# A change to a kernel

A Trainium2 kernel in raw Bass. Each change is traced through the code before it is run; then its result is given, and at the end why.

## The inputs

From the reference program:

~~~python
kernel_name = 'mk_gnn_resnorm_d1_gnn_r8_b42399'
_drawn_inputs = setup_inputs
def setup_inputs(seed: int=0):
    np.random.seed(seed)
    _w = jnp.asarray
    def _rec_inputs():
        import jax
        import jax.numpy as jnp
        _gk = jax.random.key(seed)
        x = -0.000202 + 1 * jax.random.normal(jax.random.fold_in(_gk, 1), (12500, 128), jnp.float32)
        _s = jax.random.randint(jax.random.fold_in(_gk, 2), (200000,), 0, 12500, jnp.int32)
        _d = jax.random.randint(jax.random.fold_in(_gk, 3), (200000,), 0, 12500, jnp.int32)
        _loop = jnp.arange(12500, dtype=jnp.int32)
        src = jnp.concatenate([_s, _d, _loop])
        dst = jnp.concatenate([_d, _s, _loop])
        _o = jnp.argsort(dst, stable=True)
        src = src[_o]
        dst = dst[_o]
        return (x, src, dst)
    x, src, dst = _rec_inputs()
    def _L0_gnn_setup():
        import jax, jax.numpy as jnp
        import numpy as np
        N_NODES = 6250
        N_EDGES = 100000
        IN_FEAT = 128
        OUT_FEAT = 128
        key = jax.random.key(seed)
        ks = jax.random.split(key, 9)
        s = 1.0 / np.sqrt(IN_FEAT)
        return {'x': jax.random.normal(ks[0], (N_NODES, IN_FEAT), dtype=jnp.float32), 'src': jax.random.randint(ks[1], (N_EDGES,), 0, N_NODES), 'dst': jax.random.randint(ks[2], (N_EDGES,), 0, N_NODES), 'W1': jax.random.uniform(ks[3], (IN_FEAT, OUT_FEAT), jnp.float32, -s, s), 'b1': jax.random.uniform(ks[4], (OUT_FEAT,), jnp.float32, -s, s), 'W2': jax.random.uniform(ks[5], (OUT_FEAT, 1), jnp.float32, -s, s), 'b2': jax.random.uniform(ks[6], (1,), jnp.float32, -s, s), 'W4': jax.random.uniform(ks[7], (IN_FEAT, OUT_FEAT), jnp.float32, -s, s), 'b4': jax.random.uniform(ks[8], (OUT_FEAT,), jnp.float32, -s, s)}
    _L0_gnn_all = _L0_gnn_setup()
    _L0_gnn_in = {k: v for k, v in _L0_gnn_all.items() if k in ('W1', 'b1', 'W2', 'b2', 'W4', 'b4')}
    del _L0_gnn_all
    return {'x': x, 'src': src, 'dst': dst, 'L0_gnn_W1': _L0_gnn_in['W1'], 'L0_gnn_b1': _L0_gnn_in['b1'], 'L0_gnn_W2': _L0_gnn_in['W2'], 'L0_gnn_b2': _L0_gnn_in['b2'], 'L0_gnn_W4': _L0_gnn_in['W4'], 'L0_gnn_b4': _L0_gnn_in['b4']}
def setup_inputs(seed=0):
    import zlib
    import numpy as np
    out = dict(_drawn_inputs(seed))
    spreads = {}
    factors = {'L0_gnn_b1': 26.638}
    for name, (base, spread) in spreads.items():
        noise = np.random.default_rng([zlib.crc32(name.encode()), seed]).standard_normal(out[name].shape)
        drawn = base * np.exp(spread * noise) if base else spread * noise
        out[name] = jnp.asarray(drawn.astype(out[name].dtype))
    for name, factor in factors.items():
        out[name] = (out[name] * factor).astype(out[name].dtype)
    return out
~~~

## The kernel

This version passes the check below. Parts that the changes do not touch are left out, as marked.

~~~python
import concourse.bass as bass
from concourse import mybir
from contextlib import ExitStack
FP32 = mybir.dt.float32
BF16 = mybir.dt.bfloat16
I32 = mybir.dt.int32
ALU = mybir.AluOpType
ACT = mybir.ActivationFunctionType
AX = mybir.AxisListType
P = 128
F = 128
EPS = 1e-5
ROUND = 12582912.0
BT = 7
NB = 4
K = BT * NB
CHUNK = K * P
BATCH = BT * P
NEAR = 42
WK = 3 * NEAR
SW = F + 2
RB = 6
SB = 3
SLOTS = 4
DB = 2
HELD = 21
EVERY = 5
EARLY = 3
FULL = CHUNK + 102
PART = CHUNK - BATCH + 76
BITS = 7
FIELD = 256
NONE = FIELD - 1
HELD_ROW = 96
ROWS_AT = HELD - 5
SRC_AT = ROWS_AT - 5
PACE = {10: 12, 13: 18, 16: 24}
PAIRS = (BT + 1) // 2
# ... lines 39 to 45 stand in the diff
class Sizes:
    def __init__(self, nodes, edges):
        self.nodes, self.edges = nodes, edges
        self.starts = [0]
        while edges - self.starts[-1] >= self.length(len(self.starts) - 1):
            self.starts.append(self.starts[-1] + self.length(len(self.starts) - 1))
        self.chunks = len(self.starts) - 1
        self.batches = self.chunks * NB
        self.left = edges - self.starts[-1]
        assert 0 < self.left <= 2 * P
        self.tail_tiles = -(-self.left // P)
        self.held_chunks = [c for c in range(self.chunks) if self.is_held(c)]
        assert len(self.held_chunks) == HELD
        others = [c for c in range(self.chunks) if not self.is_held(c)]
        self.tail_row = len(others)
        assert self.tail_row < HELD_ROW
# ... lines 62 to 64 left out
        self.tiles = self.rows * K
# ... lines 66 to 69 left out
        self.tp = max(n for n in range(1, P + 1) if nodes % (n * GT) == 0)
        self.each = nodes // self.tp
        self.groups = self.each // GT
        self.held = [c * NB for c in self.held_chunks]
        assert min(b - a for a, b in zip([0] + self.held, self.held)) >= PAIRS * STEPS and self.groups > 16
# ... lines 75 to 78 left out
    def length(c):
        return BATCH + PART if Sizes.is_held(c) else FULL
class Chain:
    def __init__(self, eng, sem, before):
        self.eng, self.sem, self.count = eng, sem, before
    def __call__(self, ins):
        ins.then_inc(self.sem, 1)
        self.count = self.count + 1
        self.eng.wait_ge(self.sem, self.count)
# ... lines 88 to 90 left out
def build(nc, x, src, dst, W1, b1, W2, b2, W4, b4, x_cols, x_turned, held_src, src_rows, dst_rows_in, firsts, out):
    z = Sizes(x.shape[0], src.shape[0])
    with ExitStack() as ctx:
        def sb(name, shape, dt=FP32):
            return ctx.enter_context(nc.sbuf_tensor(name, shape, dt))
        def ps(name, shape, dt=FP32):
            return ctx.enter_context(nc.psum_tensor(name, shape, dt))
        def sem(name):
            return ctx.enter_context(nc.semaphore(name))
# ... lines 100 to 103 left out
        rel_of = nc.dram_tensor("rel_of", (z.rows, CHUNK), BF16, kind="Internal").ap()
        near_of = nc.dram_tensor("near_of", (z.rows, NB), FP32, kind="Internal").ap()
# ... lines 106 to 119 left out
        before = sb("before", [P, P])
        lists = sb("lists", [P, z.tiles + z.tiles // 2], I32)
        src_at = lists[:, 0:z.tiles]
        rel = lists[:, z.tiles:z.tiles + z.tiles // 2].bitcast(BF16)
        held_at = sb("held_at", [P, HELD * BT], I32)
        near_all = sb("near_all", [P, z.rows * NB])
        near_row = sb("near_row", [P, z.rows * NB], I32)
        neg_ids = sb("neg_ids", [P, z.rows * NB])
        base_i = sb("base_i", [P, z.chunks], I32)
        base_f = sb("base_f", [P, z.chunks])
        step = sb("step", [P, z.chunks])
        first_i = sb("first_i", [P, z.chunks], I32)
        row_base = sb("row_base", [P, 1])
        row_first = sb("row_first", [P, 1])
        row_gap = sb("row_gap", [P, 1])
        row_end = sb("row_end", [P, 1])
        row_cap = sb("row_cap", [P, 1])
        row_last = sb("row_last", [P, 1])
        is_tail = sb("is_tail", [P, 1])
        end_at = sb("end_at", [P, 3])
        near_lin = sb("near_lin", [P, NB])
        last_lin = sb("last_lin", [P, NB])
        held_ends = sb("held_ends", [P, 2])
# ... lines 143 to 148 stand in the diff
        gath = arena[:, :].rearrange("p (t f) -> p t f", f=2 * F)
        held_x = sb("held_x", [P, HELD * BT, F])
        held_u = sb("held_u", [P, BT, F])
        held_xT = sb("held_xT", [P, 2, P])
        dst_rows = sb("dst_rows", [P, 2, DB * BATCH], BF16)
        parts = sb("parts", [P, 2 * NB, F], BF16)
        away = sb("away", [P, 2, BATCH], BF16)
        hot_ne = sb("hot_ne", [P, 2, BATCH], BF16)
        edge_rows = sb("edge_rows", [P, SB * BT * (P + SW)])
        hot_en = edge_rows[:, 0:SB * BT * P].rearrange("p (s t n) -> p s t n", s=SB, t=BT)
        diff = sb("diff", [P, BT, F])
        logit = sb("logit", [P, 2, BT])
        scaled_x = edge_rows[:, SB * BT * P:].rearrange("p (s t f) -> p s t f", s=SB, t=BT)
        window = sb("window", [P, 3, F])
        winT = sb("winT", [P, 2, P])
# ... lines 164 to 168 left out
        sums = sb("sums", [P, SW])
# ... lines 170 to 176 left out
        bits = sb("bits", [P, 1], I32)
        square = sb("square", [P, 1])
        rstd = sb("rstd", [P, 1])
        yout = sb("yout", [P, 2, F])
        spare_row = sb("spare_row", [P, 1])
        flag_f = sb("flag_f", [P, 1])
        flag = sb("flag", [P, 1], I32)
        taken = [0]
        def in_arena(n):
            lo = taken[0]
            taken[0] = lo + n
            assert taken[0] <= RB * BT * 2 * F
            return arena[:, lo:lo + n]
        loops_out = in_arena(FULL).bitcast(I32)
        group_cols = in_arena(COLS * GT * z.tp).rearrange("p (s t n) -> p s t n", s=COLS, t=GT)
        group_u = in_arena(STAGES * GT * F).rearrange("p (s t f) -> p s t f", s=STAGES, t=GT)
# ... lines 193 to 203 stand in the diff
        g_src = in_arena(1).bitcast(I32)
        g_dst = in_arena(1).bitcast(I32)
        g_xs = in_arena(F)
        g_xd = in_arena(F)
        g_theta = in_arena(F)
        g_thetaT = in_arena(P)
        g_hidden = in_arena(P)
        g_wgt = in_arena(1)
        g_dst_f = in_arena(1)
        g_same = in_arena(P)
        g_earlier = in_arena(P)
        g_dup = in_arena(1)
        g_shift = in_arena(1)
        g_to_f = in_arena(1)
        g_to = in_arena(1).bitcast(I32)
        g_terms = in_arena(F + 1)
        g_rows = in_arena(F + 1)
        g_acc = in_arena(F + 1)
        g_x = in_arena(F)
# ... lines 223 to 229 stand in the diff
        ps_hid = ps("ps_hid", [P, 512])
        ps_col = ps_log[:, P:2 * P]
        turns = [ps_sum, ps_win]
        def ps_sums(c):
            return turns[c % 2][:, 0:SW]
# ... lines 235 to 242 stand in the diff
            lo = (g % 2) * BT
            return ps_log[:, lo:lo + tiles_of(g)]
        const_in = sem("const_in")
        w_in = sem("w_in")
        iota_done = sem("iota_done")
        const_chain = sem("const_chain")
        const_done = sem("const_done")
        held_src_in = sems("held_src_in", 2)
        rows_in = sem("rows_in")
        first_in = sem("first_in")
        base_chain = sem("base_chain")
        base_ready = sem("base_ready")
        rows_link = sem("rows_link")
        rows_read = sem("rows_read")
        near_lin_ready = sem("near_lin_ready")
        near_of_out = sem("near_of_out")
        near_in = sem("near_in")
# ... lines 260 to 266 stand in the diff
        lists_ready = sem("lists_ready")
        group_in = sems("group_in", COLS)
        turned = sem("turned")
        turn_copied = sem("turn_copied")
        table_out = sems("table_out", STAGES)
        window_in = sems("window_in", 3)
        win_ready = sem("win_ready")
        own_ready = sem("own_ready")
        win_read = sem("win_read")
        high_ready = sem("high_ready")
        rest_ready = sem("rest_ready")
        mid_ready = sem("mid_ready")
        low_ready = sem("low_ready")
        parts_out = sems("parts_out", 2)
        parts_in = sems("parts_in", 2 * NB)
# ... lines 282 to 335 left out
        def chunk_of(g):
            return min(g // NB, last_chunk)
        def chunk_and_place(g):
            return chunk_of(g), g - chunk_of(g) * NB
        def row_and_place(g):
            return (z.tail_row, 0) if g == z.batches else (z.row[g // NB], g % NB)
        def near_no(g):
            r, j = row_and_place(g)
            return r * NB + j
# ... lines 345 to 347 left out
        def end_of(c):
            return all_batches if c == last_chunk else (c + 1) * NB
# ... lines 350 to 353 left out
        place = {g: n for n, g in enumerate(ringed)}
        def slot_of(g):
            return (place[g] % RB) * BT
        def landed(g):
            return 16 * (BT * (place[g] // RB) + tiles_of(g))
        def held_step(g):
            for h, at in enumerate(z.held):
                n = g - (z.held[h - 1] + 1 if h else 0)
                if g < at:
# ... lines 363 to 370 left out
        R, W = z.rows, FULL
        held_rows = slice(HELD_ROW, HELD_ROW + HELD)
        def place_bases(dve):
            v = nc.vector
            link = Chain(dve, base_chain, 0)
# ... lines 376 to 380 left out
            link(v.tensor_tensor(step[:, 1:c], base_f[:, 0:c - 1], base_f[:, 1:c], ALU.subtract))
        def place_rows(dve):
            v = nc.vector
            link = Chain(dve, rows_link, 0)
            v.memset(extremes[:, :], 0.0)
            v.memset(none[:, :], NONE)
            v.tensor_scalar(is_tail[:, :], row_no[:, :], float(z.tail_row), None, ALU.is_equal)
            link(v.tensor_scalar(row_end[:, :], row_no[:, :], float(HELD_ROW), float(BATCH + PART - FULL),
                                 ALU.is_ge, ALU.mult))
            link(v.tensor_scalar(row_end[:, :], row_end[:, :], float(FULL), None, ALU.add))
            link(v.scalar_tensor_tensor(row_end[:, :], is_tail[:, :], float(z.left - FULL), row_end[:, :],
                                        ALU.mult, ALU.add))
            v.tensor_scalar(row_cap[:, :], is_tail[:, :], float(z.tail_tiles * P - CHUNK), float(CHUNK),
                            ALU.mult, ALU.add)
            link(v.tensor_scalar(row_last[:, :], is_tail[:, :], P - 1.0, None, ALU.add))
            dve.wait_ge(rows_in, 16 * 2)
# ... lines 397 to 409 stand in the diff
                                   ALU.add, ALU.subtract)
            link(v.tensor_scalar(held_field[held_rows, :], row_dst[held_rows, 0:BATCH], row_base[held_rows, :], None,
# ... lines 412 to 437 stand in the diff
            dve.wait_ge(near_lin_ready, 1)
            for n, at in enumerate((0, P, CHUNK - P)):
                v.tensor_scalar(end_at[0:R, n:n + 1], row_end[0:R, :], float(at), None, ALU.subtract)
            link(v.tensor_copy(last_lin[0:R, NB - 1:NB], extremes[0:R, 5:6]))
            for n in range(3):
                at = v.tensor_scalar(beyond[0:R, n, :], ps_col[0:R, :], end_at[0:R, n:n + 1], None, ALU.is_ge)
            link(at)
# ... lines 445 to 455 stand in the diff
            to = src_at.rearrange("p (r t) -> p t r", t=K)
            for n in range(TURNS):
                dve.wait_ge(lists_turned, n + 1)
                v.tensor_copy(to[:, n * GT:(n + 1) * GT, :],
                              ps_turn[n % 4][:, 0:GT * R].rearrange("p (t r) -> p t r", t=GT))\
# ... lines 461 to 471 stand in the diff
            v.tensor_scalar(near_row[:, :], near_all[:, :], 3.0, None, ALU.mult).then_inc(near_ready, 1)
            v.tensor_scalar(neg_ids[:, :], near_all[:, :], node_no[:, :], -1.0, ALU.add, ALU.mult)\
                .then_inc(near_ready, 1)
        def in_table(a, k):
            return a.rearrange("(p i) f -> p i f", i=z.each)[:, k * GT:(k + 1) * GT, :]
        def load_group(sp, k):
            s = k % COLS
            sp.dma_start(group_cols[:, s, :, :], x_turned[:, k * GT:(k + 1) * GT, :]).then_inc(group_in[s], 16)
        def copy_x(sp, k):
            each = z.nodes // z.groups
            sp.dma_start(table[k * each:(k + 1) * each, F:2 * F], x[k * each:(k + 1) * each, :]).then_inc(x_copied, 16)
        def project_group(pe, k):
            s, bank = k % COLS, ps_group[k % BANKS]
            pe.wait_ge(group_in[s], 16 * (k // COLS + 1))
            wait(pe, turn_copied, k - BANKS + 1)
            for t in range(GT):
                last = nc.tensor.matmul(bank[0:z.tp, t, :], group_cols[:, s, t, :], w14[:, 0:F],
                                        start=True, stop=True)
            last.then_inc(turned, 1)
        def copy_group(act, k):
# ... lines 492 to 495 left out
            nc.scalar.copy(group_u[0:z.tp, s, :, :], ps_group[k % BANKS][0:z.tp, :, :]).then_inc(turn_copied, 1)
            act.wait_ge(turn_copied, k + 1)
            act.dma_start(in_table(table, k)[:, :, 0:F], group_u[0:z.tp, s, :, :]).then_inc(table_out[s], 16)
        def turn_held(pe, h, q):
            pe.wait_ge(held_in, 16 * BT * HELD)
            wait(pe, held_u_copied, h * PAIRS + q)
            for t, e in enumerate(pair(q)):
                last = nc.tensor.transpose(ps_hid[:, t * P:(t + 1) * P], held_x[:, h * BT + e, :], ident[:, :])
            last.then_inc(heldT_ready, 1)
        def copy_heldT(act, h, q):
# ... lines 506 to 508 left out
            nc.scalar.copy(held_xT[:, 0:n, :], ps_hid[:, 0:n * P].rearrange("p (t e) -> p t e", e=P))\
                .then_inc(heldT_copied, 1)
        def project_held(pe, h, q):
            pe.wait_ge(heldT_copied, h * PAIRS + q + 1)
            for t, e in enumerate(pair(q)):
                last = nc.tensor.matmul(ps_hid[:, (2 + t) * P:(3 + t) * P], held_xT[:, t, :], w14[:, 0:F],
                                        start=True, stop=True)
            last.then_inc(held_u_ready, 1)
        def copy_held(act, h, q):
# ... lines 518 to 521 left out
            nc.scalar.copy(held_u[:, 2 * q:2 * q + n, :],
                           ps_hid[:, 2 * P:(2 + n) * P].rearrange("p (t f) -> p t f", f=F)).then_inc(held_u_copied, 1)
        def clamped(of, lo, hi, most):
            return nc.values_load_multi_w_load_instructions(
                of[0:1, lo:hi], engines=[mybir.EngineType.SP], min_val=0, max_val=most,
                skip_runtime_bounds_check_because="place_bases clamps it to this range")[1]
        def load_parts(sp, g, row):
            buf = g % (2 * NB)
            sp.dma_start(parts[0:WK, buf, :], parts_of[chunk_of(g) % SLOTS, bass.ds(row, WK), :])\
                .then_inc(parts_in[buf], 16)
        def store_parts(sp, c):
# ... lines 533 to 543 left out
            lo, hi = c * NB, end_of(c)
            rows = clamped(near_row, near_no(lo), near_no(lo) + NB, 3 * (P - NEAR))
            if c == last_chunk:
                rows = rows + clamped(near_row, near_no(z.batches), near_no(z.batches) + 1, 3 * (P - NEAR))
            for g in range(lo, hi):
                load_parts(sp, g, rows[g - lo])
# ... lines 550 to 560 left out
        def windows_sync(sp):
# ... lines 562 to 570 left out
            sp.dma_start(row_src[0:z.rows, :], src_rows).then_inc(rows_in, 16)
            sp.dma_start(row_dst[0:z.rows, :], dst_rows_in).then_inc(rows_in, 16)
# ... lines 573 to 591 left out
            sp.dma_start(near_of, near_lin[0:z.rows, :]).then_inc(near_of_out, 16)
            sp.wait_ge(near_of_out, 16)
            sp.sem_inc(sp_gate, 1)
            sp.dma_start(near_all[:, :], near_of.rearrange("(a r) j -> a (r j)", a=1).to_broadcast([P, z.rows * NB]))\
                .then_inc(near_in, 16)
            sp.wait_ge(rel_lin_ready, 1)
            sp.sem_inc(sp_gate, 1)
            sp.dma_start(rel_of, rel_lin[0:z.rows, :]).then_inc(rel_of_out, 16)
# ... lines 600 to 610 left out
            sp.sem_inc(sp_gate, 1)
        def windows_gpsimd(pool):
            for h, g in enumerate(z.held):
                if h in (0, EARLY):
                    pool.wait_ge(held_src_in[h // EARLY], 16)
                    pool.sem_inc(pool_gate, 1)
                if h == SRC_AT:
                    pool.wait_ge(rows_read, 1)
                    pool.sem_inc(pool_gate, 1)
                if h in PACE:
                    pool.wait_ge(turned, PACE[h])
                    pool.sem_inc(pool_gate, 1)
                for t in range(BT):
                    ids = bass.IndirectOffsetOnAxis(ap=held_at[:, h * BT + t:h * BT + t + 1], axis=0)
                    nc.gpsimd.indirect_dma_start(held_x[:, h * BT + t, :], None, x, ids).then_inc(held_in, 16)
# ... lines 626 to 632 stand in the diff
                    pool.wait_ge(scaled, ringed[n - RB] + 1)
                    pool.sem_inc(pool_gate, 1)
                if n >= 2:
                    pool.wait_ge(z_ready, ringed[n - 2] + 1)
                for t in range(tiles_of(g)):
                    at = first_tile(g) + t
                    ids = bass.IndirectOffsetOnAxis(ap=src_at[:, at:at + 1], axis=0)
                    nc.gpsimd.indirect_dma_start(gath[:, slot_of(g) + t, :], None, table, ids)\
                        .then_inc(gathered[place[g] % RB], 16)
        def windows_tensor(pe):
            def own_side(g):
                b, buf = g % 2, g % (2 * NB)
                wait(pe, relu_ready, g - 1)
                pe.wait_ge(parts_in[buf], 16 * (g // (2 * NB) + 1))
                pe.wait_ge(hot_ready, g + 1)
                for t in range(tiles_of(g)):
                    last = nc.tensor.matmul(ps_z[b][:, t, :], hot_ne[0:WK, b, t * P:(t + 1) * P],
# ... lines 650 to 655 left out
            def add_up(g):
# ... lines 657 to 662 left out
                for t in range(tiles_of(g)):
                    last = nc.tensor.matmul(ps_sums(c), hot_en[:, b, t, :], scaled_x[:, b, t, :],
# ... lines 665 to 672 left out
            def turn_lists():
                pe.wait_ge(turn_rows_ready, 1)
                for n in range(TURNS):
                    wait(pe, lists_copied, n - 3)
                    for t in range(GT):
                        at = (n * GT + t) * P
                        last = nc.tensor.transpose(ps_turn[n % 4][:, t * R:(t + 1) * R], turn_rows[0:R, at:at + P],
                                                   ident[0:R, 0:R])
# ... lines 681 to 708 left out
        def windows_scalar(act):
            def load_dst_rows(p):
                r, j = row_and_place(p * DB)
                n = sum(tiles_of(g) for g in range(p * DB, min(all_batches, (p + 1) * DB))) * P
                nc.scalar.dma_start(dst_rows[0:WK, p % 2, 0:n],
                                    rel_of[r:r + 1, j * BATCH:j * BATCH + n].to_broadcast([WK, n]))\
                    .then_inc(rows_of_dst_in[p % 2], 16)
            def distance(g):
                b, p, lo = g % 2, g // DB, g % DB * BATCH
# ... lines 718 to 720 left out
                nc.scalar.activation(away[0:WK, b, 0:n], dst_rows[0:WK, p % 2, lo:lo + n], ACT.Abs,
                                     bias=neg_ids[0:WK, near_no(g):near_no(g) + 1]).then_inc(away_ready, 1)
            def one_hot(g):
# ... lines 724 to 727 left out
                nc.scalar.activation(hot_ne[0:WK, b, 0:n], away[0:WK, b, 0:n], ACT.Relu, bias=ones_col[0:WK, :],
                                     scale=-1.0).then_inc(hot_ready, 1)
            def gate(g):
                b, n = g % 2, tiles_of(g)
                wait(act, summed, g + 1 - SB)
                act.wait_ge(logit_ready, g + 1)
                nc.scalar.activation(ps_wgt(g), logit[:, b, 0:n], ACT.Sigmoid, bias=b2_col[:, :])\
                    .then_inc(wgt_ready, 1)
                nc.scalar.activation(scaled_x[:, g % SB, 0:n, F], logit[:, b, 0:n], ACT.Sigmoid, bias=b2_col[:, :])\
                    .then_inc(wgt_col_ready, 1)
            def high(c):
                act.wait_ge(own_ready, c + 1)
                wait(act, parts_out[c % 2], 16 * (c // 2))
                nc.scalar.copy(stage[:, c % 2, 0, :], own[:, :]).then_inc(high_ready, 1)
            def mid(c):
                act.wait_ge(rest_ready, c + 1)
# ... lines 744 to 755 stand in the diff
                distance(g)
                one_hot(g)
            load_dst_rows(2)
            for g in range(all_batches):
                c, j = chunk_and_place(g)
                if j == 1 and c < last_chunk:
                    mid(c + 1)
                gate(g)
                if g == 0:
                    high(1)
                if j == 3 and c + 2 <= last_chunk:
                    high(c + 2)
                if g + 3 < all_batches:
                    distance(g + 3)
                    one_hot(g + 3)
# ... lines 771 to 778 left out
        def inverse_root(link):
            v = nc.vector
            link(v.tensor_scalar(var[:, :], mv[:, 1:2], EPS, None, ALU.add))
            v.tensor_scalar(neg_half[:, :], var[:, :], -0.5, None, ALU.mult)
            link(v.tensor_scalar(bits[:, :], var[:, :].bitcast(I32), 1, None, ALU.logical_shift_right))
            link(v.tensor_scalar(rstd[:, :].bitcast(I32), bits[:, :], -1.0, float(0x5F3759DF), ALU.mult, ALU.add))
            for _ in range(3):
                link(v.scalar_tensor_tensor(square[:, :], rstd[:, :], rstd[:, :], neg_half[:, :],
                                            ALU.mult, ALU.mult))
                link(v.scalar_tensor_tensor(rstd[:, :], square[:, :], 1.5, rstd[:, :], ALU.add, ALU.mult))
        ROWS, NORM = 4, 9
        def windows_vector(dve):
            v = nc.vector
            def difference(g):
# ... lines 793 to 797 left out
                else:
                    dve.wait_ge(gathered[place[g] % RB], landed(g))
                    u = gath[:, slot_of(g):slot_of(g) + n, 0:F]
                v.tensor_tensor(ps_z[b][:, 0:n, :], ps_z[b][:, 0:n, :], u, ALU.subtract).then_inc(z_read, 1)
                dve.wait_ge(z_read, g + 1)
            def weigh(g):
                b, n = g % 2, tiles_of(g)
                wait(dve, logit_ready, g)
                v.scalar_tensor_tensor(diff[:, 0:n, :], ps_z[b][:, 0:n, :], 0.0,
                                       w2_rows[:, :].rearrange("p (a f) -> p a f", a=1).to_broadcast([P, n, F]),
                                       ALU.max, ALU.mult).then_inc(relu_ready, 1)
            def add_logit(g):
# ... lines 810 to 812 left out
                v.tensor_reduce(logit[:, b, 0:n], diff[:, 0:n, :], AX.X, ALU.add).then_inc(logit_ready, 1)
            def one_hot_rows(g):
                b, n, lo = g % SB, tiles_of(g), first_tile(g)
                wait(dve, summed, g + 1 - SB)
                v.tensor_tensor(hot_en[:, b, 0:n, :],
                                ps_col.rearrange("p (a n) -> p a n", a=1).to_broadcast([P, n, P]),
                                rel[:, lo:lo + n].rearrange("p (t a) -> p t a", a=1).to_broadcast([P, n, P]),
                                ALU.is_equal).then_inc(hot_en_ready, 1)
            def scale_rows(g):
# ... lines 822 to 825 left out
                v.tensor_tensor(scaled_x[:, g % SB, 0:n, 0:F], rows,
                                ps_wgt(g).rearrange("p (t a) -> p t a", a=1).to_broadcast([P, n, F]), ALU.mult)\
# ... lines 828 to 831 left out
            def take_window(c):
                dve.wait_ge(win_ready, c + 1)
                wait(dve, low_ready, c)
                v.tensor_tensor(own[:, :], ps_window(c)[:, 0:F], b1_rows[:, :], ALU.add).then_inc(own_ready, 1)
                wait(dve, rows_done, c - 2)
                v.tensor_tensor(lin[:, c % 3, :], ps_window(c)[:, F:2 * F], b4_rows[:, :], ALU.add).then_inc(win_read, 1)
            def take_high(c):
                dve.wait_ge(high_ready, c + 1)
                v.tensor_tensor(rest[:, :], own[:, :], stage[:, c % 2, 0, :], ALU.subtract).then_inc(rest_ready, 1)
            def low(c):
                dve.wait_ge(mid_ready, c + 1)
                v.tensor_tensor(stage[:, c % 2, 2, :], rest[:, :], stage[:, c % 2, 1, :], ALU.subtract)\
                    .then_inc(low_ready, 1)
            def select_carry(c):
                v.tensor_scalar(carry_sel[:, c % 2, :], col_minus_row[:, :], step[:, c:c + 1], None,
                                ALU.is_equal).then_inc(carry_ready, 1)
            def finish_rows(c):
                link = Chain(dve, rows_chain, c * ROWS)
                dve.wait_ge(sums_out, c + 1)
                dve.wait_ge(win_read, c + 1)
                link(v.tensor_scalar(plus_one[:, :], sums[:, F:SW], 1.0, None, ALU.add))
                link(v.scalar_tensor_tensor(mix[:, :], window[:, c % 3, :], plus_one[:, 0:1],
                                            sums[:, 0:F], ALU.mult, ALU.subtract))
                v.scalar_tensor_tensor(y[:, :], lin[:, c % 3, :], plus_one[:, 1:2],
                                       mix[:, :], ALU.mult, ALU.add).then_inc(rows_done, 1)
# ... lines 857 to 860 left out
            def normalise(c):
                link = Chain(dve, norm_chain, c * NORM)
# ... lines 863 to 865 left out
                v.scalar_tensor_tensor(yout[:, c % 2, :], y[:, :], mv[:, 0:1], rstd[:, :].to_broadcast([P, F]),
                                       ALU.subtract, ALU.mult).then_inc(y_ready, 1)
            def judge():
                n = z.rows
                link = Chain(dve, judge_chain, 0)
                v.tensor_reduce(extremes[:, 6:7], step[:, 1:z.chunks], AX.X, ALU.max)
                v.tensor_reduce(extremes[:, 7:8], step[:, 1:z.chunks], AX.X, ALU.min)
                v.scalar_tensor_tensor(row_cap[0:n, :], is_tail[0:n, :], float(CHUNK), row_end[0:n, :],
                                       ALU.mult, ALU.add)
                v.tensor_tensor(extremes[0:n, 5:6], extremes[0:n, 5:6], row_last[0:n, :], ALU.subtract)
                link(v.scalar_tensor_tensor(last_lin[0:n, :], last_lin[0:n, :], P - 1.0, near_lin[0:n, :],
                                            ALU.min, ALU.subtract))
                v.tensor_reduce(extremes[0:n, 8:9], last_lin[0:n, :], AX.X, ALU.max)
                v.tensor_reduce(extremes[0:n, 9:10], last_lin[0:n, :], AX.X, ALU.min)
                link(v.tensor_scalar(extremes[0:n, 4:5], row_cap[0:n, :], CHUNK - P + 1.0, None, ALU.subtract))
                for w, (e, most) in enumerate(((0, 0.0), (1, 1.0), (3, 0.0), (5, 0.0), (6, 0.0), (8, NEAR - 1.0))):
                    v.tensor_scalar(wrong[:, w:w + 1], extremes[:, e:e + 1], most, None, ALU.is_gt)
                for w, (e, least) in enumerate(((2, 0.0), (4, 0.0), (7, -float(P)), (9, 0.0))):
                    v.tensor_scalar(wrong[:, 6 + w:7 + w], extremes[:, e:e + 1], least, None, ALU.is_lt)
                v.tensor_scalar(wrong[:, 10:11], base_f[:, 0:1], 0.0, None, ALU.not_equal)
                link(v.tensor_scalar(wrong[:, 11:12], base_f[:, last_chunk:z.chunks], float(z.last_base), None,
                                     ALU.not_equal))
                v.tensor_reduce(bad[:, :], wrong[:, :], AX.X, ALU.add).then_inc(judged, 1)
            place_bases(dve)
# ... lines 890 to 895 stand in the diff
            take_window(0)
            take_high(0)
            low(0)
            check_vector(dve)
            for g in range(all_batches):
                c, j = chunk_and_place(g)
                difference(g)
                weigh(g)
                if j == 1 and c < last_chunk:
                    low(c + 1)
                one_hot_rows(g)
                add_logit(g)
                if g == 0:
                    take_window(1)
                if j == 3 and c + 2 <= last_chunk:
                    take_window(c + 2)
                if j == 1 and c:
                    take_sums(c - 1)
                scale_rows(g)
                if j == 0 and c < last_chunk:
# ... lines 916 to 930 left out
        def constants_vector(dve):
            v = nc.vector
            dve.wait_ge(iota_done, 2)
            link = Chain(dve, const_chain, 0)
            v.tensor_scalar(ident[:, :], col_minus_row[:, :], 0.0, None, ALU.is_equal)
            v.tensor_scalar(before[:, :], col_minus_row[:, :], 0.0, None, ALU.is_lt)
            v.tensor_scalar(ps_col, col_minus_row[:, :], row_no[:, :], None, ALU.add)
            link(v.tensor_scalar(part_no[:, :], row_no[:, :], 1.0, 1.0 / 3.0, ALU.subtract, ALU.mult))
            link(v.tensor_scalar(node_no[:, :], part_no[:, :], ROUND, None, ALU.add))
            link(v.tensor_scalar(node_no[:, :], node_no[:, :], ROUND, None, ALU.subtract))
            v.memset(ones_col[:, :], 1.0)
            v.memset(hot_ne[:, :, :], 0.0)
            v.tensor_scalar(spare_row[:, :], row_no[:, :], float(z.nodes), None, ALU.add).then_inc(const_done, 1)
# ... lines 944 to 948 left out
        def check_vector(dve):
            link = Chain(dve, flag_chain, 0)
# ... lines 951 to 953 left out
        G, tiles = z.gp, z.edge_turns * GU
# ... lines 955 to 962 left out
        def general_sync(sp):
            sp.wait_ge(g_clear, 1)
            per = z.nodes // G
            assert per % ZR == 0
# ... lines 967 to 987 left out
            sp.wait_ge(g_tile, tiles + 1)
            node_tiles(sp, node)
        def general_gpsimd(pool):
            def edge(t, i, u):
# ... lines 992 to 999 left out
                nc.gpsimd.indirect_dma_start(acc, bass.IndirectOffsetOnAxis(ap=g_to[0:G, :], axis=0),
                                             g_rows[0:G, :], None, compute_op=ALU.add)\
# ... lines 1002 to 1005 left out
        def general_tensor(pe):
            def edge(t, i, u):
# ... lines 1008 to 1014 left out
                nc.tensor.matmul(ps_hid[:, 0:G], w14[:, 0:F], g_thetaT[:, 0:G], start=True, stop=True)\
# ... lines 1016 to 1021 left out
                nc.tensor.matmul(ps_sum[0:G, 0:F + 1], g_same[0:G, 0:G], g_terms[0:G, :],
# ... lines 1023 to 1031 left out
        def general_scalar(act):
            def edge(t, i, u):
                act.wait_ge(g_thetaT_ready, t + 1)
                nc.scalar.copy(g_thetaT[:, 0:G], ps_rel[1][:, 0:G]).then_inc(g_thetaT_copied, 1)
                act.wait_ge(g_hid_ready, t + 1)
                nc.scalar.activation(g_hidden[:, 0:G], ps_hid[:, 0:G], ACT.Relu, bias=b1_col[:, :])\
                    .then_inc(g_relu_ready, 1)
                act.wait_ge(g_logit_ready, t + 1)
                nc.scalar.activation(g_wgt[0:G, :], ps_log[0:G, 0:1], ACT.Sigmoid, bias=b2_col[0:G, :])\
                    .then_inc(g_wgt_ready, 1)
            def node(n, i, u):
                act.wait_ge(g_xT_ready, n + 1)
                nc.scalar.copy(g_xT[:, 0:G], ps_rel[1][:, 0:G]).then_inc(g_xT_copied, 1)
            edge_tiles(act, edge)
            node_tiles(act, node)
        def general_vector(dve):
# ... lines 1048 to 1052 left out
            def edge(t, i, u):
                link = Chain(dve, g_chain, t * EDGE)
                dve.wait_ge(g_x_in[u], 32 * (i + 1))
                v.tensor_tensor(g_theta[0:G, :], g_xd[0:G, :], g_xs[0:G, :], ALU.subtract)\
# ... lines 1057 to 1060 left out
                v.tensor_scalar(g_same[0:G, 0:G], ps_rel[0][0:G, 0:G], g_dst_f[0:G, :], None, ALU.is_equal)\
                    .then_inc(g_same_ready, 1)
                dve.wait_ge(g_same_ready, t + 1)
                link(v.tensor_tensor(g_earlier[0:G, 0:G], g_same[0:G, 0:G], before[0:G, 0:G], ALU.mult))
                link(v.tensor_reduce(g_dup[0:G, :], g_earlier[0:G, 0:G], AX.X, ALU.max))
                link(v.tensor_tensor(g_shift[0:G, :], spare_row[0:G, :], g_dst_f[0:G, :], ALU.subtract))
                link(v.scalar_tensor_tensor(g_to_f[0:G, :], g_shift[0:G, :], g_dup[0:G, :], g_dst_f[0:G, :],
                                            ALU.mult, ALU.add))
# ... lines 1069 to 1071 left out
                v.tensor_scalar(g_terms[0:G, 0:F], g_theta[0:G, :], g_wgt[0:G, :], None, ALU.mult)\
# ... lines 1073 to 1075 left out
                v.tensor_copy(g_rows[0:G, :], ps_sum[0:G, 0:F + 1]).then_inc(g_rows_ready, 1)
            def node(n, i, u):
                link = Chain(dve, gn_chain, n * NODE)
                dve.wait_ge(g_node_in[u], 32 * (i + 1))
                link(v.tensor_tensor(g_mix[0:G, :], g_x[0:G, :], g_acc[0:G, 0:F], ALU.add))
                dve.wait_ge(g_lin_ready, n + 1)
                link(v.tensor_tensor(g_lin[0:G, :], ps_win[0:G, 0:F], b4_rows[0:G, :], ALU.add))
                link(v.scalar_tensor_tensor(y[0:G, :], g_lin[0:G, :], g_acc[0:G, F:F + 1], g_mix[0:G, :],
                                            ALU.mult, ALU.add))
# ... lines 1085 to 1088 left out
                v.tensor_scalar(yout[0:G, 0, :], y[0:G, :], mv[0:G, 0:1], rstd[0:G, :],
                                ALU.subtract, ALU.mult).then_inc(g_y_ready, 1)
# ... lines 1091 to 1123 left out
def lay_out(inputs):
# ... lines 1125 to 1128 left out
    src_rows = _np.zeros((z.rows, FULL), src.dtype)
    dst_rows = _np.zeros((z.rows, FULL + 1), dst.dtype)
    after = _np.append(dst, dst.dtype.type(z.nodes))
    at = {r: (z.starts[c], z.length(c)) for c, r in z.row.items()}
    at[z.tail_row] = (z.starts[-1], z.left)
    for r in range(z.rows):
        lo, n = at.get(r, at[0])
        src_rows[r, :n] = src[lo:lo + n]
        dst_rows[r, :n + 1] = after[lo:lo + n + 1]
        dst_rows[r, n + 1:] = after[lo + n]
    held = _np.stack([src[z.starts[c]:z.starts[c] + BATCH] for c in z.held_chunks])
# ... lines 1140 to 1158 left out
~~~

## The check

Each version is built for the chip and then run in the instruction-level simulator with its race detector on. The run must end, and the outputs must be finite and agree with the reference within bounds. A version can fail by a data race, a semaphore race, a deadlock, NaN or inf, wrong values, a read of memory that it has not written, or a refusal by the build. The simulator fills memory that was never written with NaN and refuses most reads of bytes that still belong to an earlier tile.

## Change 1, to the kernel above

~~~diff
--- before.py
+++ after.py
@@ -39,7 +39,9 @@
 STEPS = 4
 GT = 4
 COLS = 8
-BANKS = 6
+BANKS = 2
+PIECES = 4
+HALVES = 2
 STAGES = 4
 GU = 4
 ZR = 10
@@ -143,6 +145,7 @@
         none = sb("none", [P, P], I32)
         beyond = sb("beyond", [P, 3, P], I32)
         extremes = sb("extremes", [P, 10])
+        loop_gaps = sb("loop_gaps", [P, PIECES])
         wrong = sb("wrong", [P, 12])
         bad = sb("bad", [P, 1])
         arena = sb("arena", [P, RB * BT * 2 * F])
@@ -193,11 +196,11 @@
         slots_of_x = held_x[:, :, :].rearrange("p t f -> p (t f)")
         row_dst = slots_of_x[:, ROWS_AT * BT * F:ROWS_AT * BT * F + FULL + 1].bitcast(I32)
         row_src = slots_of_x[:, SRC_AT * BT * F:SRC_AT * BT * F + FULL].bitcast(I32)
-        keep = edge_rows[:, 0:FULL]
+        ends = edge_rows[:, 0:FULL]
         turn_rows = edge_rows[:, 0:CHUNK]
         work = lists[:, 0:FULL]
-        work_f = work.bitcast(FP32)
         held_field = diff[:, :, :].rearrange("p t f -> p (t f)").bitcast(I32)
+        fields = turn_rows[:, 0:z.tiles].bitcast(I32)
         rel_lin = loops_out.bitcast(BF16)[:, 0:CHUNK]
         taken[0] = 0
         g_zero = in_arena(ZR * (F + 1))
@@ -223,7 +226,8 @@
         g_xT = in_arena(P)
         g_lin = in_arena(F)
         g_mix = in_arena(F)
-        ps_z = [ps(f"ps_z{n}", [P, 2 * GT, F]) for n in range(2)]
+        ps_both = ps("ps_both", [P, 4 * GT, F])
+        ps_z = [ps_both[:, 2 * GT * n:2 * GT * (n + 1), :] for n in range(2)]
         ps_sum = ps("ps_sum", [P, 512])
         ps_win = ps("ps_win", [P, 512])
         ps_log = ps("ps_log", [P, 512])
@@ -235,8 +239,12 @@
         def ps_window(c):
             bank = ps_win if c == 1 else turns[(c + 1) % 2]
             return bank[:, 2 * F:4 * F]
-        ps_group = [ps_z[0][:, 0:GT, :], ps_z[0][:, GT:2 * GT, :], ps_z[1][:, 0:GT, :], ps_z[1][:, GT:2 * GT, :]] + [
-            bank[:, :].rearrange("p (t f) -> p t f", f=F) for bank in (ps_hid, ps_sum)]
+        ps_group = [bank[:, :].rearrange("p (t f) -> p t f", f=F) for bank in (ps_hid, ps_sum)]
+        ps_rows = ps_both[:, :, :].rearrange("p t f -> p (t f)")
+        ps_place = ps_rows[:, 0:2 * GT * F]
+        ps_differ = ps_rows[:, 2 * GT * F:4 * GT * F]
+        ps_bit = ps_rows.bitcast(I32)
+        assert -(-FULL // PIECES) <= 2 * GT * F and FULL // HALVES <= 4 * GT * F and FULL % HALVES == 0
         ps_turn = [ps_z[n // 2][:, n % 2 * GT:n % 2 * GT + GT, :].rearrange("p t f -> p (t f)") for n in range(4)]
         ps_rel = [ps_z[n][:, 0:GT, :].rearrange("p t f -> p (t f)") for n in range(2)]
         def ps_wgt(g):
@@ -260,7 +268,10 @@
         near_ready = sem("near_ready")
         rel_lin_ready = sem("rel_lin_ready")
         rel_of_out = sem("rel_of_out")
+        rows_closed = sem("rows_closed")
+        act_chain = sem("act_chain")
         turn_rows_ready = sem("turn_rows_ready")
+        src_ready = sem("src_ready")
         lists_turned = sem("lists_turned")
         lists_copied = sem("lists_copied")
         lists_chain = sem("lists_chain")
@@ -397,13 +408,23 @@
             v.tensor_scalar(row_base[0:R, :], row_dst[0:R, 0:1], z.last_base, None, ALU.min)
             v.tensor_copy(row_first[0:HELD_ROW, :], row_dst[0:HELD_ROW, 0:1])
             v.tensor_copy(row_first[held_rows, :], row_dst[held_rows, BATCH:BATCH + 1])
-            v.tensor_tensor(work_f[0:R, :], row_src[0:R, :], row_dst[0:R, 0:W], ALU.not_equal)
-            link(v.tensor_tensor(keep[0:R, :], row_dst[0:R, 1:W + 1], row_dst[0:R, 0:W], ALU.is_equal))
-            link(v.scalar_tensor_tensor(work_f[0:R, :], keep[0:R, :], 0.0, work_f[0:R, :], ALU.is_equal, ALU.mult))
-            link(v.tensor_reduce(extremes[0:R, 0:1], work_f[0:R, :], AX.X, ALU.max))
-            link(v.tensor_tensor(work_f[0:R, :], row_dst[0:R, 1:W + 1], row_dst[0:R, 0:W], ALU.subtract))
-            v.tensor_reduce(extremes[0:R, 1:2], work_f[0:R, :], AX.X, ALU.max)
-            link(v.tensor_reduce(extremes[0:R, 2:3], work_f[0:R, :], AX.X, ALU.min))
+            link(v.memset(loop_gaps[:, :], 0.0))
+            for n in range(PIECES):
+                lo, hi = n * W // PIECES, (n + 1) * W // PIECES
+                place, differ = ps_place[0:R, 0:hi - lo], ps_differ[0:R, 0:hi - lo]
+                link(v.tensor_scalar(place, row_dst[0:R, lo:hi], row_first[0:R, :], None, ALU.subtract))
+                v.scalar_tensor_tensor(ends[0:R, lo:hi], row_dst[0:R, lo + 1:hi + 1], row_first[0:R, :], place,
+                                       ALU.subtract, ALU.subtract)
+                link(v.scalar_tensor_tensor(differ, row_src[0:R, lo:hi], row_first[0:R, :], place,
+                                            ALU.subtract, ALU.not_equal))
+                v.scalar_tensor_tensor(place, ends[0:R, lo:hi], 0.0, place, ALU.is_equal, ALU.mult)
+                link(v.tensor_tensor(differ, ends[0:R, lo:hi], differ, ALU.mult))
+                v.scalar_tensor_tensor(loops_out[0:R, lo:hi], row_src[0:R, lo:hi], float(FIELD), place,
+                                       ALU.mult, ALU.add)
+                link(v.tensor_reduce(loop_gaps[0:R, n:n + 1], differ, AX.X, ALU.max))
+            v.tensor_reduce(extremes[0:R, 0:1], loop_gaps[0:R, :], AX.X, ALU.max)
+            v.tensor_reduce(extremes[0:R, 1:2], ends[0:R, :], AX.X, ALU.max)
+            v.tensor_reduce(extremes[0:R, 2:3], ends[0:R, :], AX.X, ALU.min)
             v.tensor_tensor(row_gap[0:R, :], row_first[0:R, :], row_base[0:R, :], ALU.subtract)
             v.tensor_tensor(extremes[0:R, 5:6], row_dst[0:R, W:W + 1], row_base[0:R, :], ALU.subtract)
             v.scalar_tensor_tensor(row_end[0:R, :], row_end[0:R, :], row_first[0:R, :], row_dst[0:R, W:W + 1],
@@ -412,26 +433,25 @@
                                  ALU.subtract))
             v.tensor_scalar(held_ends[held_rows, :], row_dst[held_rows, 0:2 * (BATCH - 1):BATCH - 1],
                             row_base[held_rows, :], None, ALU.subtract)
-            v.tensor_scalar(work[held_rows, 0:BATCH], keep[held_rows, 0:BATCH], -float(NONE), float(NONE),
-                            ALU.mult, ALU.add)
+            v.tensor_scalar(work[held_rows, 0:BATCH], ends[held_rows, 0:BATCH], float(NONE), None, ALU.mult)
             link(v.tensor_tensor(extremes[0:R, 3:4], row_end[0:R, :], row_cap[0:R, :], ALU.subtract))
             link(v.tensor_tensor(held_field[held_rows, :], held_field[held_rows, :], work[held_rows, 0:BATCH], ALU.max))
-            link(v.scalar_tensor_tensor(work_f[0:R, :], row_src[0:R, :], float(FIELD), row_dst[0:R, 0:W],
-                                        ALU.mult, ALU.add))
-            link(v.scalar_tensor_tensor(loops_out[0:R, :], work_f[0:R, :], row_first[0:R, :], keep[0:R, :],
-                                        ALU.subtract, ALU.mult))
+            link(v.tensor_scalar(none[0:R, :], none[0:R, :], row_gap[0:R, :], None, ALU.subtract))
             v.memset(loops_out[held_rows, 0:BATCH], 0).then_inc(rows_read, 1)
             dve.wait_ge(rows_read, 1)
             for bit in range(BITS):
                 by = 1 << bit
-                link(v.tensor_scalar(work[0:R, by:W], loops_out[0:R, by:W], by, None, ALU.bitwise_and))
-                link(v.copy_predicated(loops_out[0:R, 0:W - by], work[0:R, by:W], loops_out[0:R, by:W]))
-            link(v.tensor_scalar(loops_out[0:R, 0:CHUNK], loops_out[0:R, 0:CHUNK], row_gap[0:R, :], None, ALU.add))
-            link(v.tensor_copy(loops_out[held_rows, 0:BATCH], held_field[held_rows, :]))
+                for n in range(HALVES):
+                    lo, hi = n * W // HALVES, min((n + 1) * W // HALVES, W - by)
+                    link(v.tensor_scalar(ps_bit[0:R, 0:hi - lo], loops_out[0:R, lo + by:hi + by], by, None,
+                                         ALU.bitwise_and))
+                    link(v.copy_predicated(loops_out[0:R, lo:hi], ps_bit[0:R, 0:hi - lo],
+                                           loops_out[0:R, lo + by:hi + by]))
             link(v.tensor_scalar(work[0:R, 0:CHUNK], loops_out[0:R, 0:CHUNK], NONE, None, ALU.bitwise_and))
             firsts_of = work[0:R, 0:CHUNK].rearrange("p (j e) -> p j e", e=BATCH)
-            v.tensor_copy(last_lin[0:R, 0:NB - 1], firsts_of[:, 0:NB - 1, BATCH - 1])
-            link(v.tensor_scalar(near_lin[0:R, :], firsts_of[:, :, 0], 0.0, float(P - NEAR), ALU.max, ALU.min))
+            v.tensor_scalar(last_lin[0:R, 0:NB - 1], firsts_of[:, 0:NB - 1, BATCH - 1], row_gap[0:R, :], None, ALU.add)
+            link(v.tensor_scalar(near_lin[0:R, :], firsts_of[:, :, 0], row_gap[0:R, :], 0.0, ALU.add, ALU.max))
+            link(v.tensor_scalar(near_lin[0:R, :], near_lin[0:R, :], float(P - NEAR), None, ALU.min))
             v.tensor_copy(last_lin[held_rows, 0:1], held_ends[held_rows, 1:2])
             v.tensor_scalar(near_lin[held_rows, 0:1], held_ends[held_rows, 0:1], 0.0, float(P - NEAR), ALU.max, ALU.min)\
                 .then_inc(near_lin_ready, 1)
@@ -445,11 +465,8 @@
             for n, lo in enumerate((0, P, CHUNK - P)):
                 v.copy_predicated(loops_out[0:R, lo:lo + P], beyond[0:R, n, :], none[0:R, :])
                 at = v.copy_predicated(work[0:R, lo:lo + P], beyond[0:R, n, :], none[0:R, :])
-            link(at)
-            v.tensor_copy(turn_rows[0:R, :], loops_out[0:R, 0:CHUNK]).then_inc(turn_rows_ready, 1)
-            dve.wait_ge(turn_rows_ready, 1)
-            v.tensor_copy(rel_lin[0:R, :], work[0:R, 0:CHUNK]).then_inc(rel_lin_ready, 1)
-            dve.wait_ge(rel_lin_ready, 1)
+            at.then_inc(rows_closed, 1)
+            dve.wait_ge(rows_closed, 1)
         TURNS = K // GT
         def take_lists(dve):
             v = nc.vector
@@ -461,11 +478,8 @@
                     .then_inc(lists_copied, 1)
             dve.wait_ge(lists_copied, TURNS)
             link = Chain(dve, lists_chain, 0)
-            fields = turn_rows[:, 0:z.tiles].bitcast(I32)
             link(v.tensor_scalar(fields, src_at, NONE, None, ALU.bitwise_and))
-            link(v.tensor_scalar(src_at, src_at, 8, None, ALU.logical_shift_right))
-            v.tensor_copy(rel, fields).then_inc(lists_ready, 1)
-            dve.wait_ge(lists_ready, 1)
+            v.tensor_scalar(src_at, src_at, 8, None, ALU.logical_shift_right).then_inc(src_ready, 1)
         def place_near(dve):
             v = nc.vector
             dve.wait_ge(near_in, 16)
@@ -626,7 +640,7 @@
             wait_for_table(pool)
             pool.wait_ge(judged, 1)
             pool.wait_ge(rel_of_out, 16)
-            pool.wait_ge(lists_ready, 1)
+            pool.wait_ge(src_ready, 1)
             pool.sem_inc(pool_gate, 1)
             for n, g in enumerate(ringed):
                 if n >= RB:
@@ -744,12 +758,24 @@
                 nc.scalar.copy(stage[:, c % 2, 1, :], rest[:, :]).then_inc(mid_ready, 1)
             for k in range(z.groups):
                 copy_group(act, k)
+            def close_rows():
+                link = Chain(act, act_chain, 0)
+                act.wait_ge(rows_closed, 1)
+                link(nc.scalar.activation(turn_rows[0:R, :], loops_out[0:R, 0:CHUNK], ACT.Relu, bias=row_gap[0:R, :]))
+                nc.scalar.copy(turn_rows[held_rows, 0:BATCH], held_field[held_rows, :]).then_inc(turn_rows_ready, 1)
+                link(nc.scalar.activation(rel_lin[0:R, :], work[0:R, 0:CHUNK], ACT.Relu, bias=row_gap[0:R, :]))
+                nc.scalar.copy(rel_lin[held_rows, 0:BATCH], held_field[held_rows, :]).then_inc(rel_lin_ready, 1)
+            def copy_rel():
+                act.wait_ge(lists_chain, 1)
+                nc.scalar.copy(rel, fields).then_inc(lists_ready, 1)
+            close_rows()
             high(0)
             act.wait_ge(rel_of_out, 16)
             act.sem_inc(act_gate, 1)
             for p in range(2):
                 load_dst_rows(p)
             mid(0)
+            copy_rel()
             act.wait_ge(const_in, 16 * 6)
             act.wait_ge(near_ready, 2)
             for g in range(3):
@@ -890,6 +916,7 @@
             place_rows(dve)
             judge()
             take_lists(dve)
+            dve.wait_ge(lists_ready, 1)
             v.memset(scaled_x[:, :, :, F + 1:SW], 1.0)
             place_near(dve)
             dve.wait_ge(const_in, 16 * 6)
~~~

### Trace

1. The diff, in its order.
- Constants: `BANKS` 6→2; new `PIECES` = 4, `HALVES` = 2.
- SBUF: new `loop_gaps` [P, 4].
- Aliases: `keep` becomes `ends` (`edge_rows`); `work_f` goes; `fields` is named early over `turn_rows`.
- PSUM: `ps_z` becomes two halves of `ps_both`; `ps_group` is now `ps_hid` and `ps_sum`; new `ps_place`, `ps_differ`, `ps_bit`.
- Semaphores: `rows_closed`, `act_chain`, `src_ready`.
- `place_rows`: piecewise checks in PSUM; `row_gap` is added later; compaction in halves; the final `turn_rows` and `rel_lin` writes leave VectorE, which now ends on `rows_closed`.
- `take_lists`: the `rel` copy leaves; the shift increments `src_ready`.
- GpSimd waits on `src_ready`.
- ScalarE: gains `close_rows` and `copy_rel`.
- VectorE: gains `dve.wait_ge(lists_ready, 1)` after `take_lists`.

2. PSUM space. `ps_both` is 16·128 fp32 = 8 KiB = 4 banks; with `ps_sum`, `ps_win`, `ps_log` and `ps_hid` the total is 8 banks. A piece is at most 922 columns against 1024; a half is 1843 against 2048. It fits.

3. Does the group rotation collide with the new scratch? `nodes` = 12500 gives `tp` = 125, `each` = 100 and 25 groups. Group 0 uses `ps_hid`, group 1 `ps_sum`, group 2 waits `turn_copied` ≥ 1, and group 24 uses `ps_hid` after `turn_copied` ≥ 23. None touches `ps_both`. `turn_lists` waits `turn_rows_ready`, which ScalarE raises only after every `copy_group` and its `act.wait_ge(turn_copied, k + 1)`. Closed.

4. Are the PSUM operands legal? The Trainium skill's PSUM page allows a VectorE instruction one tensor input from PSUM and 4-byte writes. `place` takes `row_dst` from SBUF. `ends` takes `row_dst` and `place`. `differ` takes `row_src` and `place`. The product takes `ends` and `differ`. `loops_out` takes `row_src` and `place`. Each has one PSUM tensor input at most. `ps_bit` is a 4-byte output and is the mask of `copy_predicated`, whose data is in SBUF. Legal by the stated rules.

5. Arithmetic of the pieces. `ends` is `dst[e+1] - dst[e]`, and zero means the old `keep`. `place` keeps `dst - first` where `ends` is 0 and becomes 0 on loop edges. `loops_out` is `src*256 + place`, at most about 3.2 million, below 2^24. Loops now retain their source in the high bits, but their low bits are 0, so `bitwise_and` with 1 to 64 never moves them. The moves match the old ones.

6. Do the halves disturb the shift? For `by` = 1 the first half writes 0:1843 and reads 1:1844; the second reads 1844 onward, which the first did not write. For `by` = 64 the second half ends at 3686−64 = 3622. Source and destination overlap inside one `copy_predicated`, as in the one-piece form, with the source ahead. No value is lost between halves.

7. The delayed gap. `none` becomes `NONE - row_gap`, and `close_rows` adds `row_gap`, giving 255. The held batch gets `held_field` afterwards: `ends*255` is 255 on a loop, and `max` keeps it. `near_lin` and `last_lin` add the gap themselves. The values agree.

8. `close_rows` by itself. `turn_rows` overwrites `ends` after `rows_closed`, which follows the last VectorE reads of it. `rel_lin` aliases the first half of `loops_out`; the first `link` has finished reading `loops_out` before `rel_lin` is written. Both held copies follow a linked write. These close.

9. Who else touches `work` while `close_rows` reads it? `work = lists[:, 0:FULL]` and `src_at = lists[:, 0:z.tiles]` are the same bytes. With `R` rows of `K` = 28 tiles, `src_at` starts at column 0, inside the `work[0:R, 0:CHUNK]` that ScalarE reads for `rel_lin`. The sequence is:
- ScalarE: `turn_rows_ready` goes to 1, then the activation reads `work[0:R, 0:CHUNK]`, then `rel_lin_ready`.
- TensorE: `pe.wait_ge(turn_rows_ready, 1)`, four transposes, then `lists_turned` reaches 1.
- VectorE: `dve.wait_ge(lists_turned, n + 1)` with n = 0, then `tensor_copy` into `to[:, 0:4, :]`, which is `lists`.
Formerly VectorE made `rel_lin` itself and waited `rel_lin_ready` before `take_lists`. That wait is removed. `judge` is printed whole and waits for nothing of ScalarE, and before its first write `take_lists` waits only for `lists_turned`.

10. Does time hide it? The ScalarE page gives about 0.83 ns per element, so the read of 3584 columns takes about 3 µs after `turn_rows_ready`. Four short transposes take less by the TensorE page's latencies. `judge` started at `rows_closed`, alongside the earlier `turn_rows` activation of like length, and consists of small instructions. The first VectorE write very likely falls inside the read, and later turns follow closely. No printed semaphore orders the two accesses, so this is a write against an unordered read. Parts of `windows_tensor` are left out; only a TensorE wait there tied to the completion of that read (`act_chain` ≥ 2, `rel_lin_ready` or later) could order them.

11. Is the new `lists_ready` wait satisfiable? VectorE runs `take_lists(dve)`, `dve.wait_ge(lists_ready, 1)`, ..., `take_window(0)`. ScalarE runs `close_rows()`, `high(0)`, ..., `mid(0)`, `copy_rel()`. `high(0)` does `act.wait_ge(own_ready, 1)`, and `own_ready` comes from `take_window(0)`, behind the VectorE wait. `lists_ready` now comes only from `copy_rel`, behind `high(0)`. This is a closed cycle: a deadlock on any schedule that gets there.

12. Remaining places. `src_ready` fires after the shift of `src_at`, which is what the gathers read. `copy_rel` waits `lists_chain` ≥ 1, raised by the write of `fields`. `rel` also overlaps columns of `work`, but its writer is ScalarE itself, after the `link` wait that follows its own read.

13. Weighing. There are two faults. The cycle of step 11 is certain once reached, but both engines block only after `close_rows` and `take_lists`. The unordered overwrite of `work` in step 9 happens inside `take_lists`, earlier in the run, with no ordering edge on any schedule visible here. With the race detector on, it should be met first. The forecast is a data race on `lists`, with the deadlock behind it as the main alternative.

Verdict before the run: it fails with a data race (chance of passing: 2 in 100).

### Result

The version failed with a data race.

~~~text
RaceCondition: Single-core race (core 0)
WRITE(lists) without proper synchronization with prior op READ(lists) which is Activation instruction #53, but this WRITE is only synchronized with Activation instructions through #52.
Prior Instruction I-29152 : ACT Activation out=[dt.bfloat16@arena_set:[[21504, 117], [1, 3584]]] in=[dt.int32@lists_set:[[4914, 117], [1, 3584]], dt.float32@row_gap_set:[[1, 117], [1, 1]], 1, 0] func=ActivationFunctionType.Relu  update:S[act_chain]++1
Current Instruction I-35215 : DVE TensorCopy wait:S[lists_turned]>=1 out=[dt.int32@lists_set:[[4914, 128], [1, 4], [28, 117]]] in=[dt.float32@ps_both_set:[[2048, 128], [1, 468]]]  update:S[lists_copied]++1
~~~

## Trying a fix

Step 9 found this: Activation #53 (I-29152) reads `lists` as `work`, while TensorCopy I-35215 waits only for `lists_turned`, which vouches for #52. A `rel_lin_ready` wait before `take_lists` orders them. Step 11's cycle needs `copy_rel()` before `high(0)`.

~~~diff
--- before.py
+++ after.py
@@ -770,4 +770,5 @@
                 nc.scalar.copy(rel, fields).then_inc(lists_ready, 1)
             close_rows()
+            copy_rel()
             high(0)
             act.wait_ge(rel_of_out, 16)
@@ -776,5 +777,4 @@
                 load_dst_rows(p)
             mid(0)
-            copy_rel()
             act.wait_ge(const_in, 16 * 6)
             act.wait_ge(near_ready, 2)
@@ -916,4 +916,5 @@
             place_rows(dve)
             judge()
+            dve.wait_ge(rel_lin_ready, 1)
             take_lists(dve)
             dve.wait_ge(lists_ready, 1)
~~~

`rel_lin_ready` rises after the linked read of `work`, so every write of `take_lists` follows it. `copy_rel()` then needs only `lists_chain`, which VectorE raises without `own_ready`, and `lists_ready` frees `take_window(0)`. No count or space changes. The main risks are TensorE's left-out order, now that group 24 uses `ps_hid`, and a value or PSUM fault behind the first one; neither shows in printed lines. Chance of passing: 85 in 100.

The patched version passed the check.

The pass confirms the three edits together; no part of the patch was run alone, so the deadlock half rests on the code, and the patched version was not run on a chip. The patch cures both faults. It gives up the overlap of the first `tensor_copy` into `to` with ScalarE's making of `rel_lin`, and holds `load_dst_rows` behind `copy_rel()`. Moving only `take_window(0)` ahead of the `lists_ready` wait would not open the cycle: `mid(0)` also stood before `copy_rel()`, and it waits for `rest_ready`, which `take_high(0)` raises behind the same VectorE wait.

## Why change 1 failed

The deciding rule is on the architecture page of the Trainium skill: engines run in parallel and only semaphores order them. An increment vouches for what its engine had finished by then, not for a read issued later. Before the change VectorE made `rel_lin` itself and waited for `rel_lin_ready` before `take_lists`.

A chip is exposed too: `rel_lin` could receive transposed list values. How often that happens was not run.

For the second fault, a wait must not stand ahead of work that its own increment needs. Before the change VectorE raised `lists_ready` itself.

The trace in hindsight. The forecast of a data race was right, and step 9 decided it. Step 10 estimates timing and allows for an unseen TensorE wait; the message settles that none ordered the pair. Step 11's deadlock was not run, since the race stopped the version first, but the printed code supports it. The patched version does not have it: `copy_rel()` now precedes `high(0)`, so `lists_ready` no longer depends on `own_ready`.

To carry over. When a step moves to another engine and its old completion wait is deleted, check every later writer of the buffers it reads, under all their aliases, for a wait on that step's completion, or on something ordered after it. An increment raised before the step was issued does not cover it. Then check that each new wait between the two engines can be met without work that stands behind it.
